# A change to a kernel

A Trainium2 kernel in Tile for eight cores. Each change is traced through the code before it is run; then its result is given, and at the end why.

## The inputs

From the reference program:

~~~python
kernel_name = 'mk_cond_resid_d4_seqx_r4_ec006d'
~~~

The reference program's inputs, by name, type and shape, before any split over the cores:

~~~text
x: bfloat16 [2, 1024, 256]
cond_1024: bfloat16 [2, 256]
L0_cond_Wx: bfloat16 [256, 256]
L0_cond_Wh: bfloat16 [256, 256]
L0_cond_b: bfloat16 [256]
L1_cond_Wx: bfloat16 [256, 1024]
L1_cond_Wh: bfloat16 [256, 1024]
L1_cond_b: bfloat16 [1024]
L2_cond_Wx: bfloat16 [256, 256]
L2_cond_Wh: bfloat16 [256, 256]
L2_cond_b: bfloat16 [256]
L3_cond_Wx: bfloat16 [256, 1024]
L3_cond_Wh: bfloat16 [256, 1024]
L3_cond_b: bfloat16 [1024]
~~~

## The kernel

This version passes the check below.

~~~python
from concourse import mybir
import concourse.bass as bass
from concourse.masks import make_identity
ACT = mybir.ActivationFunctionType
OP = mybir.AluOpType
BF = mybir.dt.bfloat16
F32 = mybir.dt.float32
EN = mybir.EngineType
N = 280
HALO = 32
SHIFT = N - HALO
PASSES = {0: (4, 4, 4, 4), 2: (5, 5, 5)}
NP = {l: len(p) for l, p in PASSES.items()}
HALVES = {0: (0, 1), 2: (1,)}
NS = 4
TOL = 2.0 ** -5
RMS = 2.0 ** -6
NBS = (140, 140)
OFF = (0, NBS[0])
NB = N // 2
def input_shard_spec():
    return {}
class Graph:
    LAT = {("PE", "ACT"): 197, ("PE", "DVE"): 197, ("PE", "POOL"): 200, ("PE", "PE"): 0,
           ("ACT", "ACT"): 77, ("ACT", "DVE"): 150, ("ACT", "PE"): 174, ("ACT", "POOL"): 180,
           ("DVE", "ACT"): 128, ("DVE", "DVE"): 127, ("DVE", "PE"): 149, ("DVE", "POOL"): 155,
           ("POOL", "ACT"): 130, ("POOL", "DVE"): 78, ("POOL", "PE"): 100, ("POOL", "POOL"): 60}
    def __init__(self):
        self.ops = []
        self.tag = None
    def add(self, eng, dur, deps, fn, tail=0):
        op = [eng, dur, [d for d in deps if d is not None], fn, [], self.tag, len(self.ops), tail]
        self.ops.append(op)
        return op
    def topological(self):
        users, left, out = [[] for _ in self.ops], [], []
        for op in self.ops:
            left.append(len(op[2]) + len(op[4]))
            for d in op[2] + op[4]:
                users[d[6]].append(op)
        todo = [op for op in self.ops if not left[op[6]]]
        while todo:
            op = todo.pop()
            out.append(op)
            for u in users[op[6]]:
                left[u[6]] -= 1
                if not left[u[6]]:
                    todo.append(u)
        assert len(out) == len(self.ops)
        return out
    def chain(self, items):
        last = {}
        for _, op in sorted(items, key=lambda i: i[0]):
            if op[0] in last:
                op[4].append(last[op[0]])
            last[op[0]] = op
    def priorities(self):
        prio = [0.0] * len(self.ops)
        for op in reversed(self.topological()):
            prio[op[6]] += op[1]
            for d in op[2]:
                prio[d[6]] = max(prio[d[6]], prio[op[6]] + self.LAT[d[0], op[0]])
            for d in op[4]:
                prio[d[6]] = max(prio[d[6]], prio[op[6]])
        return prio
    def order(self, prio):
        users = [[] for _ in self.ops]
        left = [len(op[2]) + len(op[4]) for op in self.ops]
        for op in self.ops:
            for d in op[2]:
                users[d[6]].append((op, self.LAT[d[0], op[0]]))
            for d in op[4]:
                users[d[6]].append((op, 0))
        ready = [0.0] * len(self.ops)
        free = {e: 0.0 for e in ("PE", "ACT", "DVE", "POOL")}
        avail = [op for op in self.ops if not left[op[6]]]
        order = []
        while avail:
            best = min(avail, key=lambda op: (max(ready[op[6]], free[op[0]]), -prio[op[6]]))
            t0 = max(ready[best[6]], free[best[0]])
            avail.remove(best)
            order.append((t0, len(order), best))
            free[best[0]] = t0 + best[1]
            for u, lat in users[best[6]]:
                ready[u[6]] = max(ready[u[6]], t0 + best[1] + lat)
                left[u[6]] -= 1
                if not left[u[6]]:
                    avail.append(u)
        assert len(order) == len(self.ops)
        self.total = max(t0 + op[1] for t0, _, op in order)
        return sorted(order, key=lambda o: o[:2])
    def emit(self, filler):
        pe = 0.0
        for t, _, op in self.order(self.priorities()):
            if op[0] == "PE":
                n = min(3, int(0.45 * (t - pe) / 72))
                if n:
                    filler(n)
                pe = t + op[1]
            op[3]()
def sequential(tc, ins, out, pairs, ident, ones, sb, ps):
    nc = tc.nc
    xs = sb.tile([128, 2, 2048], BF, name="xs")
    xsb = xs[:].rearrange("p k (b t) -> p k b t", b=2)
    xin = sb.tile([128, 256], BF, name="xin")
    h = sb.tile([128, 2, 2], BF, name="hs")
    h0 = sb.tile([128, 2, 2], BF, name="hs0")
    c = sb.tile([128, 2, 2], F32, name="cs")
    S = sb.tile([128, 6, 2], F32, name="Ss")
    T = sb.tile([128, 2, 2], F32, name="Ts")
    xr = ins["x"].rearrange("b t d -> (b t) d")
    def psum(dt):
        t = ps.tile([128, 2, NB], dt, name="sq", tag="rnn")
        return t[:].rearrange("p a b -> p (a b)")
    with tc.For_i(0, 2048, 128) as i:
        nc.sync.dma_start(out=xin[:], in_=xr[bass.ds(i, 128), :])
        tp = psum(BF)
        for k in range(2):
            nc.tensor.transpose(tp[:, k * 128:(k + 1) * 128], xin[:, k * 128:(k + 1) * 128], ident[:])
            nc.vector.tensor_copy(xs[:, k, bass.ds(i, 128)], tp[:, k * 128:(k + 1) * 128])
    nc.sync.dma_start(out=xin[0:2, :], in_=ins["cond_1024"][:, :])
    tp = psum(BF)
    for k in range(2):
        nc.tensor.transpose(tp[:, 0:2], xin[0:2, k * 128:(k + 1) * 128], ident[0:2, 0:2])
        nc.vector.tensor_copy(h0[:, k, :], tp[:, 0:2])
    w = {}
    for key, t in pairs.items():
        w[key] = sb.tile([128] + list(t.shape[2:]), BF, name=f"{key[0]}{key[1]}now")
    with tc.For_i(0, 2, 1) as pair:
        for key, t in pairs.items():
            src = t[:, bass.ds(pair, 1)]
            if key[0] == "b":
                nc.vector.tensor_copy(w[key][:], src.rearrange("p o g -> p (o g)"))
            else:
                nc.vector.tensor_copy(w[key][:], src.rearrange("p o k g -> p (o k) g"))
        for r in range(2):
            M = 2 if r == 0 else 8
            nc.vector.tensor_copy(h[:], h0[:])
            nc.vector.memset(c[:], 0.0)
            with tc.For_i(0, 1024, 1) as t:
                G = psum(F32)
                for m in range(M):
                    o = G[:, 2 * m:2 * m + 2]
                    sl = slice(m * 128, (m + 1) * 128)
                    for k in range(2):
                        nc.tensor.matmul(o, w["Wx", r][:, k, sl], xsb[:, k, :, bass.ds(t, 1)], start=(k == 0), stop=False)
                        nc.tensor.matmul(o, w["Wh", r][:, k, sl], h[:, k, :], start=False, stop=False)
                    nc.tensor.matmul(o, w["b", r][:, sl], ones[:, 0:2], start=False, stop=True)
                if M == 2:
                    nc.scalar.activation(h[:].rearrange("p a b -> p (a b)"), G[:, 0:4], ACT.Tanh)
                else:
                    nc.scalar.activation(S[:].rearrange("p a b -> p (a b)"), G[:, 0:12], ACT.Sigmoid)
                    nc.scalar.activation(T[:].rearrange("p a b -> p (a b)"), G[:, 12:16], ACT.Tanh)
                    nc.vector.tensor_tensor(c[:], S[:, 2:4], c[:], OP.mult)
                    nc.vector.tensor_tensor(T[:], S[:, 0:2], T[:], OP.mult)
                    nc.vector.tensor_tensor(c[:], c[:], T[:], OP.add)
                    nc.scalar.activation(T[:], c[:], ACT.Tanh)
                    nc.vector.tensor_tensor(h[:], S[:, 4:6], T[:], OP.mult)
                xt = xsb[:, :, :, bass.ds(t, 1)].rearrange("p k b o -> p k (b o)")
                nc.vector.tensor_tensor(xt, xt, h[:], OP.add)
    orows = out.rearrange("b t d -> (b t) d")
    with tc.For_i(0, 2048, 128) as i:
        tp = psum(BF)
        for k in range(2):
            nc.tensor.transpose(tp[:, k * 128:(k + 1) * 128], xs[:, k, bass.ds(i, 128)], ident[:])
        nc.vector.tensor_copy(xin[:], tp[:, 0:256])
        nc.sync.dma_start(out=orows[bass.ds(i, 128), :], in_=xin[:])
def kernel(tc, ins, outs):
    nc = tc.nc
    out = outs[0]
    with tc.sbuf_pool(name="sb", bufs=1) as sb, \
         tc.sbuf_pool(name="wk", bufs=2) as wk, \
         tc.psum_pool(name="psl", bufs=1) as psl, \
         tc.psum_pool(name="psr", bufs=2) as psr:
        W = {}
        Bs = {}
        pairs = {}
        for r, G in ((0, 256), (1, 1024)):
            for nm in ("Wx", "Wh"):
                pairs[nm, r] = t = sb.tile([128, 2, 2, G], BF, name=f"{nm}{r}")
                W[nm, r], W[nm, r + 2] = t[:, 0], t[:, 1]
            pairs["b", r] = t = sb.tile([128, 2, G], BF, name=f"b{r}")
            Bs[r], Bs[r + 2] = t[:, 0], t[:, 1]
        def load(eng, nm, l):
            if nm == "b":
                eng.dma_start(out=Bs[l][0:1, :], in_=ins[f"L{l}_cond_b"].rearrange("(o g) -> o g", o=1))
            else:
                eng.dma_start(out=W[nm, l], in_=ins[f"L{l}_cond_{nm}"].rearrange("(k p) g -> p k g", p=128))
        ones = sb.tile([128, 256], BF, name="ones")
        nc.vector.memset(ones[:], 1.0)
        for l in range(4):
            nc.vector.memset(Bs[l], 0.0)
        load(nc.scalar, "Wx", 0)
        cpid = nc.scalar.partition_id()
        pid = nc.sync.partition_id()
        row = (pid // 4) * 1024 + (pid % 4) * SHIFT
        xrows = ins["x"].rearrange("b t d -> (b t) d")
        Q = N // 4
        xn = sb.tile([Q, 4, 256], BF, name="xn")
        cn = sb.tile([1, 256], BF, name="cn")
        nc.sync.dma_start(out=xn[:], in_=xrows[bass.ds(row, N), :].rearrange("(p r) d -> p r d", r=4))
        nc.scalar.dma_start(out=cn[:], in_=ins["cond_1024"][bass.ds(cpid // 4, 1), :])
        load(nc.scalar, "Wh", 0)
        load(nc.sync, "b", 0)
        for l in range(1, 4):
            for nm in ("Wx", "b", "Wh"):
                load(nc.sync, nm, l)
        warm = sb.tile([128, 2], F32, name="warm")
        nc.scalar.activation(warm[:, 0:1], ones[:, 0:1], ACT.Sigmoid)
        nc.scalar.activation(warm[:, 1:2], ones[:, 0:1], ACT.Tanh)
        ident = sb.tile([128, 128], BF, name="ident")
        make_identity(nc, ident[:])
        GB = [[psl.tile([128, 512], F32, name=f"G{B}{q}") for q in range(3)] for B in range(2)]
        zero = sb.tile([128, 128], BF, name="zero")
        nc.gpsimd.memset(zero[:], 0.0)
        def gs(B, m):
            return GB[B][0 if m < 3 else 1 if m < 6 else 2][:, (m % 3) * NBS[B]:(m % 3 + 1) * NBS[B]]
        def mm(o, w, m, x, start, stop):
            nc.tensor.matmul(o, w[:, m * 128:(m + 1) * 128], x, start=start, stop=stop, skip_group_check=True)
        def filler(n):
            for _ in range(n):
                nc.tensor.matmul(GB[0][2][:, 340:340 + NB], zero[:], ones[:, 0:NB], start=False, stop=False, skip_group_check=True)
        wt = psr.tile([128, 2, 256], F32, name="wt", tag="rnn")
        for _ in range(36):
            nc.tensor.matmul(wt[:, 0, 0:NB], ones[:, 0:128], ones[:, 0:NB], start=True, stop=True, skip_group_check=True)
        nc.tensor.matmul(GB[0][2][:, 340:340 + NB], zero[:], ones[:, 0:NB], start=True, stop=False, skip_group_check=True)
        x0 = sb.tile([128, 2, N], BF, name="x0")
        xv = x0[:].rearrange("p k (q r) -> p k r q", r=4)
        for k in range(2):
            tp = psr.tile([128, 4, Q], BF, name="tp", tag="rnn")
            for r in range(4):
                nc.tensor.transpose(tp[:, r, :], xn[:, r, k * 128:(k + 1) * 128], ident[0:Q, 0:Q])
            (nc.vector.tensor_copy if k == 0 else nc.scalar.copy)(xv[:, k], tp[:])
        tc_ = psr.tile([128, 2, 2], BF, name="tc", tag="rnn")
        for k in range(2):
            nc.tensor.transpose(tc_[:, k, 0:1], cn[:, k * 128:(k + 1) * 128], ident[0:1, 0:1])
        cond = sb.tile([128, 2, 1], BF, name="cond")
        nc.vector.tensor_copy(cond[:], tc_[:, :, 0:1])
        bcol = {}
        def bcol_mm(l):
            for m in range(2):
                mm(GB[0][2][:, 500 + l + m:501 + l + m], Bs[l], m, ones[:, 0:1], False, False)
        def bcol_copy(l):
            nc.vector.tensor_copy(bcol[l][:], GB[0][2][:, 500 + l:502 + l])
        for l in (0, 2):
            bcol[l] = sb.tile([128, 2], F32, name=f"bcol{l}")
        bcol_mm(0)
        bcol_copy(0)
        hr = {}
        for l in (0, 2):
            for p in range(NP[l]):
                t = sb.tile([128, 2, N + 1], BF, name=f"h{l}_{p}")
                nc.gpsimd.tensor_copy(t[:, :, 0:1], cond[:])
                hr[l, p] = t
        dhs = {}
        for q in range(3):
            for B in range(2):
                t = sb.tile([128, 2, NBS[B] + 1], BF, name=f"dh{B}_{q}")
                if B == 0:
                    if q == 2:
                        nc.gpsimd.tensor_copy(t[:, :, 0:1], cond[:])
                    else:
                        nc.gpsimd.memset(t[:, :, 0:1], 0.0)
                dhs[B, q] = t
        def dhof(B, s):
            return dhs[B, s % 2 if s else 2]
        g = Graph()
        def blk(B):
            return slice(OFF[B], OFF[B] + NBS[B])
        BIDX = {0: 0, 1: 1, 2: 2, 3: 3, 5: 4, 7: 5}
        stat = sb.tile([128, 32], F32, name="stat")
        RES = 24
        ends = []
        def bound(i, which, ap, deps, eng="POOL"):
            o = 2 * BIDX[i] + (0 if which == "start" else 12)
            q = g.add(eng, 130 if eng == "POOL" else 75, deps, lambda: (nc.gpsimd if eng == "POOL" else nc.vector).tensor_copy(
                stat[:, o:o + 2].rearrange("p (a n) -> p a n", n=1), ap()))
            ends.append(q)
            return q
        def addop(eng, t, B, in0, in1, op, deps, prio_dur=None):
            e = nc.vector if eng == "DVE" else nc.gpsimd
            return g.add(eng, 69 + NBS[B] / 0.96 if eng == "DVE" else 95 + 4.04 * NBS[B], deps,
                         lambda: e.tensor_tensor(t[:, :, blk(B)], in0(), in1(), op))
        def rnn(l, xin):
            Wx, Wh = W["Wx", l], W["Wh", l]
            ends_, groups = [], []
            lastp = None
            for p, (xt, xd) in enumerate(xin):
                L = PASSES[l][p]
                halves = p in HALVES[l]
                cuts = (0, L) if halves else (0, 2, L) if L < 8 else (0, 4, L)
                ends_.append([])
                for part in range(2 if halves else 1):
                    c0 = OFF[part] if halves else 0
                    nch = (NBS[part] if halves else N) // L
                    c1 = c0 + nch * L
                    A = None
                    for a, z in zip(cuts, cuts[1:]):
                        cell = {}
                        n = (z - a) * nch
                        own = halves and l == 0 and p == 0
                        def pre(m, xt=xt, cell=cell, a=a, z=z, n=n, L=L, c0=c0, c1=c1, part=part, own=own):
                            if m == 0:
                                cell["G"] = GB[1][part][:, 0:2 * n].rearrange("p (m n) -> p m n", m=2) if own else \
                                    psr.tile([128, 2, 256], F32, name="G", tag="rnn")
                            o = cell["G"][:, m, 0:n].rearrange("p (r c) -> p r c", r=z - a)
                            for k in range(2):
                                xs = xt[:, k, c0:c1].rearrange("p (c r) -> p r c", r=L)[:, a:z, :]
                                mm(o, Wx[:, k], m, xs, m == 0 and k == 0, False)
                        P = []
                        for m in range(2):
                            P.append(g.add("PE", 2 * max(26, n / 1.94),
                                           (xd[part:part + 1] if halves else xd) + P +
                                           (groups[-2] if len(groups) > 1 and not own else []),
                                           lambda m=m, f=pre: f(m)))
                            if m == 0 and not own:
                                if lastp:
                                    P[0][2].append(lastp)
                                lastp = P[0]
                        for r in range(a, z):
                            def rec(k, ms, p=p, r=r, cell=cell, a=a, L=L, c0=c0, c1=c1, nch=nch):
                                src = hr[l, p if r else p - 1][:, k, c0 + r:c1:L]
                                for m in ms:
                                    mm(cell["G"][:, m, (r - a) * nch:(r - a + 1) * nch], Wh[:, k], m, src, False, k == 1)
                            def act(m, p=p, r=r, cell=cell, a=a, L=L, c0=c0, c1=c1, nch=nch):
                                nc.scalar.activation(hr[l, p][:, m, c0 + 1 + r:c1 + 1:L],
                                                     cell["G"][:, m, (r - a) * nch:(r - a + 1) * nch], ACT.Tanh,
                                                     bias=bcol[l][:, m:m + 1])
                            Rr = P
                            if p or r:
                                d = max(26, nch / 1.94)
                                before = [A] if r else ends_[p - 1][:part + 1] if halves else ends_[p - 1]
                                R0 = g.add("PE", 2 * d, P + [o[0] for o in before], lambda f=rec: f(0, (0, 1)))
                                R1 = g.add("PE", d, [R0] + [o[1] for o in before], lambda f=rec: f(1, (0,)))
                                R2 = g.add("PE", d, [R0] + [o[1] for o in before], lambda f=rec: f(1, (1,)))
                                Rr = [R1, R2]
                            A = [g.add("ACT", 50 + 0.836 * nch, [Rr[m]], lambda m=m, f=act: f(m)) for m in range(2)]
                        if own:
                            gfree.append(A)
                        else:
                            groups.append(A)
                    ends_[p].append(A)
                if not halves:
                    ends_[p].append(A)
            return ends_
        def residual(col, a, b, deps, n, eng="POOL", of=None):
            cell = {}
            def sub():
                cell["t"] = sb.tile([128, 2, n // 2], BF, name=f"res{col}")
                cell["v"] = cell["t"][:, :, 0:n // 2]
                e = nc.vector if eng == "DVE" else nc.gpsimd
                e.tensor_tensor(cell["v"], a(), b(), OP.subtract)
            def sq():
                v = cell["v"]
                nc.vector.tensor_tensor_reduce(v, v, v, 1.0 / ((of or n) * RMS * RMS), 0.0, OP.mult, OP.add, stat[:, col:col + 1])
            q = g.add(eng, 95 + 2 * n if eng == "POOL" else 70 + n / 1.92, deps, sub)
            ends.append(g.add("DVE", 70 + n, [q], sq))
            return q
        def hblk(t, B):
            return t[:, :, 1 + OFF[B]:1 + OFF[B] + NBS[B]]
        PHASE = {"k0T": (-.055, .648), "k0S0": (-.104, .718), "k0S1": (.082, .817), "k1T": (0, .686), "k1S0": (.033, .768),
                 "k1S1": (.131, .866), "T": (.101, .828), "S0": (.177, .904), "S1": (.416, 1.012), "V0": (.325, 1.052),
                 "V1": (.363, 1.09), "c0": (.44, 1.129), "c1": (.646, 1.236), "t0": (.566, 1.304), "t1": (.772, 1.378),
                 "h0": (.737, 1.42), "h1": (.868, 1.55), "d0": (.81, 1.588), "d1": (.941, 1.626)}
        ORD = ((6, 7), (0, 1, 2), (3, 4, 5))
        prev_last = [[], []]
        gfree = []
        slots = {}
        def use(key, writers, readers=()):
            v = [list(writers), list(readers)]
            slots.setdefault(key, []).append(v)
            return v
        def close():
            for uses in slots.values():
                for old, new in zip(uses, uses[1:]):
                    for wr in new[0]:
                        wr[2] += [o for o in old[0] + old[1] if o is not wr and o not in wr[2]]
        def lstm(l, xparts, sweeps, change):
            Wx, Wh, b = W["Wx", l], W["Wh", l], Bs[l]
            ops_out = {}
            base = 0 if l == 1 else NS
            pe = [n / 1.944 for n in NBS]
            pre = [[], []]
            for B in range(2):
                for q, ms in enumerate(ORD):
                    last = list(prev_last[B][q]) if prev_last[B] else []
                    for m in ms:
                        last = [g.add("PE", pe[B], last, lambda B=B, m=m: mm(gs(B, m), b, m, ones[:, 0:NBS[B]], m % 3 == 0, False))]
                    for f, d in xparts:
                        for m in ms:
                            for k in range(2):
                                last = [g.add("PE", pe[B], d[B] + last, lambda B=B, m=m, k=k, f=f: mm(gs(B, m), Wx[:, k], m, f(B, k), False, False))]
                    pre[B].append(last[0])
            cyc = []
            st = [{}, {}]
            edge = {}
            ho = [None, None]
            cc = [None, None]
            cprev = [None, None]
            for s in range(sweeps):
                for B in range(2):
                    e = st[B]
                    if B == 0:
                        eold = e.get("w")
                    g.tag = (l, s, B)
                    w = {}
                    gate = pre[B]
                    dxg = [None] * 3
                    if s in change:
                        if B == 0:
                            dxt = sb.tile([128, 2, N], BF, name=f"dx{l}_{s}")
                        in0, in1, dd = change[s](B)
                        D = addop("DVE", dxt, B, in0, in1, OP.subtract, dd)
                        dxg = []
                        for ms, a in zip(ORD, e["acts"]):
                            lastp = D
                            for k in range(2):
                                lastp = g.add("PE", pe[B] * len(ms), [lastp, a], lambda ms=ms, k=k, B=B, dxt=dxt: [
                                    mm(gs(B, m), Wx[:, k], m, dxt[:, k, blk(B)], False, False) for m in ms])
                            dxg.append(lastp)
                    if s > 0:
                        dt_ = dhof(B, s - 1)
                        k0 = [g.add("PE", pe[B] * len(ms), [e["dh"][0], edge[s - 1] if B else None, a], lambda B=B, dt_=dt_, ms=ms: [
                            mm(gs(B, m), Wh[:, 0], m, dt_[:, 0, 0:NBS[B]], False, False) for m in ms]) for ms, a in zip(ORD, e["acts"])]
                        cyc += [(s + PHASE["k0" + q][B], o) for q, o in zip(("T", "S0", "S1"), k0)]
                        gate = [g.add("PE", pe[B] * len(ms), [lk, e["dh"][1]], lambda B=B, dt_=dt_, ms=ms: [
                            mm(gs(B, m), Wh[:, 1], m, dt_[:, 1, 0:NBS[B]], False, True) for m in ms]) for ms, lk in zip(ORD, k0)]
                    if s > 0:
                        cyc += [(s + PHASE["k1" + q][B], o) for q, o in zip(("T", "S0", "S1"), gate)]
                        e["w"]["used"][1].extend(k0 + gate)
                        if B == 1:
                            eold["usee"][1].extend(k0 + gate)
                    nb = NBS[B]
                    def get(w, key, shape, dt, B=B):
                        if key not in w:
                            w[key] = wk.tile(shape, dt, name=key, tag=f"{key}{B}")
                        return w[key]
                    def aT(B=B, w=w, get=get, nb=nb):
                        nc.scalar.activation(get(w, "T", [128, 2, nb], BF)[:].rearrange("p a n -> p (a n)"),
                                             GB[B][2][:, 0:2 * nb], ACT.Tanh)
                    def aS(q, B=B, w=w, get=get, nb=nb):
                        nc.scalar.activation(get(w, "S", [128, 6, nb], BF)[:, 3 * q:3 * q + 3].rearrange("p a n -> p (a n)"),
                                             GB[B][q][:, 0:3 * nb], ACT.Sigmoid)
                    T = g.add("ACT", 50 + 1.672 * nb, [gate[0], dxg[0]], aT)
                    S0 = g.add("ACT", 50 + 2.508 * nb, [gate[1], dxg[1]], lambda f=aS: f(0))
                    S1 = g.add("ACT", 50 + 2.508 * nb, [gate[2], dxg[2]], lambda f=aS: f(1))
                    e["acts"] = [T, S0, S1]
                    cyc += [(s + PHASE[q][B], o) for q, o in zip(("T", "S0", "S1"), e["acts"])]
                    def fv(j, w=w, get=get, nb=nb):
                        nc.vector.tensor_tensor(get(w, "v", [128, 2, nb], BF)[:, j], w["S"][:, j], w["T"][:, j], OP.mult)
                    def fscan(j, B=B, w=w, get=get, nb=nb):
                        c = get(w, "c", [128, 2, nb], F32)
                        init = 0.0 if B == 0 else w["w0"]["c"][:, j, NBS[0] - 1:NBS[0]]
                        nc.vector.tensor_tensor_scan(c[:, j], w["S"][:, 2 + j], w["v"][:, j], init, OP.mult, OP.add)
                    def fth(j, w=w, get=get, nb=nb):
                        nc.scalar.activation(get(w, "th", [128, 2, nb], BF)[:, j], w["c"][:, j], ACT.Tanh)
                    def fhn(j, B=B, s=s, w=w, get=get, nb=nb):
                        if s == 0:
                            w["h"] = dhof(B, 0)[:, :, 1:nb + 1]
                        nc.vector.tensor_tensor(get(w, "h", [128, 2, nb], BF)[:, j], w["S"][:, 4 + j], w["th"][:, j], OP.mult)
                    def fdh(j, B=B, w=w, s=s, ow=e.get("ow"), nb=nb):
                        d = dhof(B, s)[:, j, 1:nb + 1]
                        nc.vector.tensor_tensor(d, w["h"][:, j], ow["h"][:, j], OP.subtract)
                    sc, th, hn, dh, vs = [], [], [], [], []
                    def keep(nm, j, o):
                        cyc.append((s + PHASE[nm + str(j)][B], o))
                    for j in range(2):
                        V = g.add("DVE", 69 + nb / 1.92, [T, S0], lambda j=j, f=fv: f(j))
                        keep("V", j, V)
                        vs.append(V)
                        dep = [V, S0 if j == 0 else S1]
                        if B == 1:
                            dep.append(st[0]["sc"][j])
                        sc.append(g.add("DVE", 50 + 2.08 * nb + 60 * B, dep, lambda j=j, f=fscan: f(j)))
                        th.append(g.add("ACT", 93 + 0.836 * nb, [sc[j]], lambda j=j, f=fth: f(j)))
                        keep("c", j, sc[j])
                        keep("t", j, th[j])
                    if B == 1:
                        w["w0"] = st[0]["wcur"]
                    for j in range(2):
                        hn.append(g.add("DVE", 69 + nb / 1.92, [th[j], S1], lambda j=j, f=fhn: f(j)))
                        keep("h", j, hn[j])
                    if s == 0:
                        dh = hn
                    elif s < sweeps - 1:
                        for j in range(2):
                            dh.append(g.add("DVE", 69 + nb / 1.92, [hn[j]] + e.get("mmr", []), lambda j=j, f=fdh: f(j)))
                            keep("d", j, dh[j])
                    else:
                        ow = e["ow"]
                        rs = residual(RES + l - 1 + B, lambda w=w: w["h"][:], lambda ow=ow: ow["h"][:], hn, 2 * NBS[B],
                                      eng="POOL" if l == 1 or B == 0 else "DVE")
                        which, col = ("start", HALO - 1) if B == 0 else ("end", nb - 1)
                        be = "POOL" if l == 1 or B == 0 else "DVE"
                        bh = bound(l, which, lambda w=w, col=col: w["h"][:, :, col:col + 1], hn, be)
                        bc = bound(l + 4, which, lambda w=w, col=col: w["c"][:, :, col:col + 1], sc, be)
                    e["sc"] = sc
                    e["wcur"] = w
                    e["ow"] = w
                    e["dh"] = dh
                    e["hn"] = hn
                    ops_out[s, B] = (w, hn)
                    i = (base + s) % 2
                    dn = s % 2 if s else 2
                    if s:
                        w["use"] = use(("h", B, (base // NS * (NS - 1) + s - 1) % 2), hn, dh)
                        e["use"][1].extend(dh)
                    w["usec"] = use(("c", B, i), sc, th)
                    if B == 1:
                        st[0]["w"]["usec"][1].extend(sc)
                    use(("S", B, i), [S0, S1], hn + sc + vs)
                    use(("T", B, i), [T], vs)
                    use(("th", B, i), th, hn)
                    use(("v", B, i), vs, sc)
                    if s < sweeps - 1:
                        w["used"] = use(("dh", B, dn), dh)
                        if s == 0:
                            w["use"] = w["used"]
                    if s == sweeps - 1:
                        w["use"][1].extend([rs, bh])
                        e["use"][1].append(rs)
                        w["usec"][1].append(bc)
                    e["use"] = w["use"]
                    e["w"] = w
                    if s < sweeps - 1:
                        if B == 0:
                            edge[s] = g.add("POOL", 130, dh, lambda s=s: nc.gpsimd.tensor_copy(
                                dhof(1, s)[:, :, 0:1], dhof(0, s)[:, :, NBS[0]:NBS[0] + 1]))
                            w["used"][1].append(edge[s])
                            w["usee"] = use(("edge", dn), [edge[s]])
                g.tag = None
                prev_last[0] = [[o] for o in st[0]["acts"]]
                prev_last[1] = [[o] for o in st[1]["acts"]]
            g.chain(cyc)
            return ops_out
        def stream(nm, base, hid, eng="DVE"):
            t = sb.tile([128, 2, N], BF, name=nm)
            ops = []
            for B in range(2):
                f, d, u = hid(B)
                ops.append(addop(eng, t, B, lambda B=B: base[0][:, :, blk(B)], f, OP.add, [base[1][B]] + d))
                if u is not None:
                    u[1].append(ops[-1])
            return t, ops
        def of_pass(l, p, acts):
            return lambda B: (lambda: hblk(hr[l, p], B), acts[p][B], None)
        def of_sweep(o, s):
            return lambda B: (lambda: o[s, B][0]["h"][:], o[s, B][1], o[s, B][0]["use"])
        xin = (x0, [None, None])
        a0 = rnn(0, [(x0, [])] * NP[0])
        if HALVES[0]:
            prev_last[1] = [[]] + gfree
        x1 = stream("x1", xin, of_pass(0, NP[0] - 1, a0), "POOL")
        def chunks(l, a):
            pe = NP[l] - 1
            L = PASSES[l][pe]
            residual(RES + 4 + l // 2, lambda: hr[l, pe][:, :, L:N:L], lambda: hr[l, pe - 1][:, :, L:N:L], a[pe][0] + a[pe][1],
                     2 * (N // L - 1), of=2 * N)
            bound(l, "start", lambda: hr[l, pe][:, :, HALO:HALO + 1], a[pe][0] + a[pe][1])
            bound(l, "end", lambda: hr[l, pe][:, :, N:N + 1], a[pe][0] + a[pe][1])
        chunks(0, a0)
        x1a = stream("x1a", xin, of_pass(0, 1, a0))
        o1 = lstm(1, [(lambda B, k: x1a[0][:, k, blk(B)], [[x1a[1][0]], [x1a[1][1]]])], NS,
                  {2: lambda B: (lambda: hblk(hr[0, NP[0] - 1], B), lambda: hblk(hr[0, 1], B), a0[NP[0] - 1][B])})
        x2 = {s: stream(f"x2_{s}", x1, of_sweep(o1, s), "DVE" if s == NS - 1 else "DVE") for s in range(1, NS)}
        bm = g.add("PE", 60, [o1[0, 0][1][0]], lambda: bcol_mm(2))
        bc = g.add("DVE", 70, [bm], lambda: bcol_copy(2))
        a2 = rnn(2, [(x2[s][0], x2[s][1] + ([bc] if s == 1 else [])) for s in range(1, NS)])
        chunks(2, a2)
        xe, ae = x2[NS - 1], NP[2] - 1
        x3a = stream("x3a", x2[NS - 2], of_pass(2, ae - 1, a2), "DVE")
        y3 = sb.tile([128, 2, N], BF, name="y3")
        y3o = [addop("POOL", y3, B, lambda B=B: x3a[0][:, :, blk(B)], lambda B=B: xe[0][:, :, blk(B)], OP.subtract,
                     [x3a[1][B], xe[1][B]]) for B in range(2)]
        x3 = stream("x3", xe, of_pass(2, ae, a2), "POOL")
        o3 = lstm(3, [(lambda B, k: x3a[0][:, k, blk(B)], [[x3a[1][0]], [x3a[1][1]]])], NS,
                  {2: lambda B: (lambda: hblk(hr[2, ae], B), lambda: y3[:, :, blk(B)], a2[ae][B] + [y3o[B]])})
        R2 = [n // 2 for n in NBS]
        mine = [sb.tile([R2[B], 2, 256], BF, name=f"mine{B}") for B in range(2)]
        nc.gpsimd.memset(stat[:, 30:32], 0.0)
        copied = []
        for B in range(2):
            cell = {}
            def xsrc(k, j, B=B):
                return x3[0][:, k, OFF[B] + j:OFF[B] + NBS[B]:2]
            def hsrc(k, j, B=B):
                return o3[NS - 1, B][0]["h"][:, k, j:NBS[B]:2]
            def ftr(src, k, first, last, cell=cell, B=B):
                for j in range(2):
                    if first:
                        cell[j] = psr.tile([128, 256], F32, name="tp2", tag="rnn")
                    nc.tensor.matmul(cell[j][0:R2[B], k * 128:(k + 1) * 128], src(k, j), ident[:], start=first, stop=last,
                                     skip_group_check=True)
            dx = [x3[1][B]]
            dh = [[o3[NS - 1, B][1][k]] for k in range(2)]
            lx = o3[NS - 2, B][1][0]
            dx = dx + copied
            for k in range(2):
                lx = g.add("PE", 132, dx + [lx], lambda f=ftr, s=xsrc, k=k: f(s, k, k == 0, False))
            for k in range(2):
                lx = g.add("PE", 132, dh[k] + [lx], lambda f=ftr, s=hsrc, k=k: f(s, k, False, k == 1))
            def fcp(j, eng, cell=cell, B=B):
                eng(mine[B][:, j, :], cell[j][0:R2[B], :])
            copied = [g.add("DVE", 331, [lx], lambda f=fcp: f(0, nc.vector.tensor_copy), 3600 - 1600 * B)]
            copied.append(g.add("ACT", 265, [lx], lambda f=fcp: f(1, nc.scalar.copy), 3600 - 1600 * B))
        close()
        with tc.manual_schedule(engines={EN.PE, EN.Activation, EN.DVE, EN.Pool}):
            g.emit(filler)
        every = [sb.tile([R2[B], 8, 512], BF, name=f"every{B}") for B in range(2)]
        stats = sb.tile([128, 8, 32], F32, name="stats")
        with tc.collective(replica_groups=[list(range(8))], shared_outs=[every[0][:], every[1][:], stats[:]], sems=3) as cc:
            recv = cc.sems
            for i, (d, m) in enumerate(((every[0][:], mine[0][:].rearrange("p a d -> p (a d)")),
                                        (every[1][:], mine[1][:].rearrange("p a d -> p (a d)")), (stats[:], stat[:]))):
                cc.remote_dma_broadcast_einops(d, m, remote_sem=recv[i], repeat="R p f -> S p R f")
            cc.wait_inc(recv[0], 16, acquire=[every[0][:]])
            cc.wait_inc(recv[1], 16, acquire=[every[1][:]])
            cc.wait_inc(recv[2], 16, acquire=[stats[:]])
        H2 = HALO // 2
        for b in range(2):
            eng = nc.sync if b == 0 else nc.scalar
            rows = out[b, HALO:1024, :].rearrange("(q u r) d -> u q (r d)", u=SHIFT // 2, r=2)
            eng.dma_start(out=out[b, 0:HALO, :].rearrange("(u r) d -> u (r d)", r=2), in_=every[0][0:H2, 4 * b, :])
            eng.dma_start(out=rows[0:R2[0] - H2], in_=every[0][H2:R2[0], 4 * b:4 * b + 4, :])
            eng.dma_start(out=rows[R2[0] - H2:R2[0] + R2[1] - H2], in_=every[1][:, 4 * b:4 * b + 4, :])
        NCK = 72 + 64
        sv = stats[:].rearrange("p (b q) f -> p b q f", b=2)
        ok = sb.tile([128, NCK], F32, name="ok")
        okb = ok[:, 0:72].rearrange("p (b q f) -> p b q f", b=2, q=3)
        d1 = sb.tile([128, 72], F32, name="d1")
        d1v = d1[:].rearrange("p (b q f) -> p b q f", b=2, q=3)
        d2 = sb.tile([128, 72], F32, name="d2")
        for b in range(2):
            nc.vector.tensor_tensor(d1v[:, b], sv[:, b, 1:4, 0:12], sv[:, b, 0:3, 12:24], OP.subtract)
            nc.vector.tensor_tensor(okb[:, b], sv[:, b, 1:4, 0:12], sv[:, b, 1:4, 0:12], OP.mult)
        nc.vector.tensor_scalar(ok[:, 0:72], ok[:, 0:72], 1.0, TOL * TOL, OP.max, OP.mult)
        nc.vector.tensor_tensor(d2[:], d1[:], d1[:], OP.mult)
        nc.vector.tensor_tensor(ok[:, 0:72], d2[:], ok[:, 0:72], OP.is_le)
        nc.vector.tensor_scalar(ok[:, 72:NCK].rearrange("p (r f) -> p r f", r=8), stats[:, :, RES:RES + 8], 1.0, None, OP.is_le)
        okm = sb.tile([128, 1], F32, name="okm")
        nc.vector.tensor_reduce(okm[:], ok[:], mybir.AxisListType.X, OP.min)
        okf = sb.tile([128, 1], BF, name="okf")
        nc.vector.tensor_copy(okf[:], okm[:])
        vt = psr.tile([128, 2, NB], F32, name="vt", tag="rnn")
        nc.tensor.matmul(vt[0:1, 0, 0:1], okf[:], ones[:, 0:1], start=True, stop=True)
        bad = sb.tile([1, 1], mybir.dt.int32, name="bad")
        nc.vector.tensor_scalar(bad[:], vt[0:1, 0, 0:1], 127.5, None, OP.is_lt)
        flag = nc.values_load(bad[:], min_val=0, max_val=1)
        with tc.If(flag):
            sequential(tc, ins, out, pairs, ident, ones, sb, psr)
~~~

## The check

Each version is built for the chip and then run in the instruction-level simulator with its race detector on. The run must end, and the outputs must be finite and agree with the reference within bounds. A version can fail by a data race, a semaphore race, a deadlock, NaN or inf, wrong values, a read of memory that it has not written, or a refusal by the build. The simulator fills memory that was never written with NaN and refuses most reads of bytes that still belong to an earlier tile. Tile gives a tile its slot at its first write; tiles of one tag take their slots in the order in which the code first writes them, while other ready work may be reordered; a deadlock over slots is found when the kernel is built.

## Change 1, to the kernel above

~~~diff
--- before.py
+++ after.py
@@ -226,26 +226,21 @@
         nc.tensor.matmul(GB[0][2][:, 340:340 + NB], zero[:], ones[:, 0:NB], start=True, stop=False, skip_group_check=True)
         x0 = sb.tile([128, 2, N], BF, name="x0")
         xv = x0[:].rearrange("p k (q r) -> p k r q", r=4)
+        tps = []
         for k in range(2):
             tp = psr.tile([128, 4, Q], BF, name="tp", tag="rnn")
             for r in range(4):
                 nc.tensor.transpose(tp[:, r, :], xn[:, r, k * 128:(k + 1) * 128], ident[0:Q, 0:Q])
-            (nc.vector.tensor_copy if k == 0 else nc.scalar.copy)(xv[:, k], tp[:])
+            tps.append(tp)
+        for c in range(2):
+            half = slice(c * Q // 2, (c + 1) * Q // 2)
+            nc.vector.tensor_copy(xv[:, 0, :, half], tps[0][:, :, half])
+            nc.scalar.copy(xv[:, 1, :, half], tps[1][:, :, half])
         tc_ = psr.tile([128, 2, 2], BF, name="tc", tag="rnn")
         for k in range(2):
             nc.tensor.transpose(tc_[:, k, 0:1], cn[:, k * 128:(k + 1) * 128], ident[0:1, 0:1])
         cond = sb.tile([128, 2, 1], BF, name="cond")
         nc.vector.tensor_copy(cond[:], tc_[:, :, 0:1])
-        bcol = {}
-        def bcol_mm(l):
-            for m in range(2):
-                mm(GB[0][2][:, 500 + l + m:501 + l + m], Bs[l], m, ones[:, 0:1], False, False)
-        def bcol_copy(l):
-            nc.vector.tensor_copy(bcol[l][:], GB[0][2][:, 500 + l:502 + l])
-        for l in (0, 2):
-            bcol[l] = sb.tile([128, 2], F32, name=f"bcol{l}")
-        bcol_mm(0)
-        bcol_copy(0)
         hr = {}
         for l in (0, 2):
             for p in range(NP[l]):
@@ -268,7 +263,7 @@
         def blk(B):
             return slice(OFF[B], OFF[B] + NBS[B])
         BIDX = {0: 0, 1: 1, 2: 2, 3: 3, 5: 4, 7: 5}
-        stat = sb.tile([128, 32], F32, name="stat")
+        stat = sb.tile([128, 32], BF, name="stat")
         RES = 24
         ends = []
         def bound(i, which, ap, deps, eng="POOL"):
@@ -282,7 +277,7 @@
             return g.add(eng, 69 + NBS[B] / 0.96 if eng == "DVE" else 95 + 4.04 * NBS[B], deps,
                          lambda: e.tensor_tensor(t[:, :, blk(B)], in0(), in1(), op))
         def rnn(l, xin):
-            Wx, Wh = W["Wx", l], W["Wh", l]
+            Wx, Wh, b = W["Wx", l], W["Wh", l], Bs[l]
             ends_, groups = [], []
             lastp = None
             for p, (xt, xd) in enumerate(xin):
@@ -307,34 +302,31 @@
                             for k in range(2):
                                 xs = xt[:, k, c0:c1].rearrange("p (c r) -> p r c", r=L)[:, a:z, :]
                                 mm(o, Wx[:, k], m, xs, m == 0 and k == 0, False)
-                        P = []
+                            mm(cell["G"][:, m, 0:n], b, m, ones[:, 0:n], False, False)
+                        P = None
                         for m in range(2):
-                            P.append(g.add("PE", 2 * max(26, n / 1.94),
-                                           (xd[part:part + 1] if halves else xd) + P +
-                                           (groups[-2] if len(groups) > 1 and not own else []),
-                                           lambda m=m, f=pre: f(m)))
+                            P = g.add("PE", 3 * max(30, n / 1.94),
+                                      (xd[part:part + 1] if halves else xd) + [P] + ([groups[-2]] if len(groups) > 1 and not own else []),
+                                      lambda m=m, f=pre: f(m))
                             if m == 0 and not own:
                                 if lastp:
-                                    P[0][2].append(lastp)
-                                lastp = P[0]
+                                    P[2].append(lastp)
+                                lastp = P
                         for r in range(a, z):
-                            def rec(k, ms, p=p, r=r, cell=cell, a=a, L=L, c0=c0, c1=c1, nch=nch):
-                                src = hr[l, p if r else p - 1][:, k, c0 + r:c1:L]
-                                for m in ms:
-                                    mm(cell["G"][:, m, (r - a) * nch:(r - a + 1) * nch], Wh[:, k], m, src, False, k == 1)
-                            def act(m, p=p, r=r, cell=cell, a=a, L=L, c0=c0, c1=c1, nch=nch):
-                                nc.scalar.activation(hr[l, p][:, m, c0 + 1 + r:c1 + 1:L],
-                                                     cell["G"][:, m, (r - a) * nch:(r - a + 1) * nch], ACT.Tanh,
-                                                     bias=bcol[l][:, m:m + 1])
+                            def rec(p=p, r=r, cell=cell, a=a, L=L, c0=c0, c1=c1, nch=nch):
+                                for k in range(2):
+                                    for m in range(2):
+                                        src = hr[l, p if r else p - 1][:, k, c0 + r:c1:L]
+                                        mm(cell["G"][:, m, (r - a) * nch:(r - a + 1) * nch], Wh[:, k], m, src, False,
+                                           k == 1 and m == 1)
+                            def act(p=p, r=r, cell=cell, a=a, L=L, c0=c0, c1=c1, nch=nch):
+                                nc.scalar.activation(hr[l, p][:, :, c0 + 1 + r:c1 + 1:L],
+                                                     cell["G"][:, :, (r - a) * nch:(r - a + 1) * nch], ACT.Tanh)
                             Rr = P
                             if p or r:
-                                d = max(26, nch / 1.94)
-                                before = [A] if r else ends_[p - 1][:part + 1] if halves else ends_[p - 1]
-                                R0 = g.add("PE", 2 * d, P + [o[0] for o in before], lambda f=rec: f(0, (0, 1)))
-                                R1 = g.add("PE", d, [R0] + [o[1] for o in before], lambda f=rec: f(1, (0,)))
-                                R2 = g.add("PE", d, [R0] + [o[1] for o in before], lambda f=rec: f(1, (1,)))
-                                Rr = [R1, R2]
-                            A = [g.add("ACT", 50 + 0.836 * nch, [Rr[m]], lambda m=m, f=act: f(m)) for m in range(2)]
+                                Rr = g.add("PE", 4 * max(26, nch / 1.94),
+                                           [P] + ([A] if r else ends_[p - 1][:part + 1] if halves else ends_[p - 1]), rec)
+                            A = g.add("ACT", 50 + 1.68 * nch, [Rr], act)
                         if own:
                             gfree.append(A)
                         else:
@@ -383,7 +375,7 @@
             pre = [[], []]
             for B in range(2):
                 for q, ms in enumerate(ORD):
-                    last = list(prev_last[B][q]) if prev_last[B] else []
+                    last = prev_last[B][q:q + 1]
                     for m in ms:
                         last = [g.add("PE", pe[B], last, lambda B=B, m=m: mm(gs(B, m), b, m, ones[:, 0:NBS[B]], m % 3 == 0, False))]
                     for f, d in xparts:
@@ -529,8 +521,8 @@
                             w["used"][1].append(edge[s])
                             w["usee"] = use(("edge", dn), [edge[s]])
                 g.tag = None
-                prev_last[0] = [[o] for o in st[0]["acts"]]
-                prev_last[1] = [[o] for o in st[1]["acts"]]
+                prev_last[0] = st[0]["acts"]
+                prev_last[1] = st[1]["acts"]
             g.chain(cyc)
             return ops_out
         def stream(nm, base, hid, eng="DVE"):
@@ -543,29 +535,27 @@
                     u[1].append(ops[-1])
             return t, ops
         def of_pass(l, p, acts):
-            return lambda B: (lambda: hblk(hr[l, p], B), acts[p][B], None)
+            return lambda B: (lambda: hblk(hr[l, p], B), [acts[p][B]], None)
         def of_sweep(o, s):
             return lambda B: (lambda: o[s, B][0]["h"][:], o[s, B][1], o[s, B][0]["use"])
         xin = (x0, [None, None])
         a0 = rnn(0, [(x0, [])] * NP[0])
         if HALVES[0]:
-            prev_last[1] = [[]] + gfree
+            prev_last[1] = [None] + gfree
         x1 = stream("x1", xin, of_pass(0, NP[0] - 1, a0), "POOL")
         def chunks(l, a):
             pe = NP[l] - 1
             L = PASSES[l][pe]
-            residual(RES + 4 + l // 2, lambda: hr[l, pe][:, :, L:N:L], lambda: hr[l, pe - 1][:, :, L:N:L], a[pe][0] + a[pe][1],
+            residual(RES + 4 + l // 2, lambda: hr[l, pe][:, :, L:N:L], lambda: hr[l, pe - 1][:, :, L:N:L], a[pe],
                      2 * (N // L - 1), of=2 * N)
-            bound(l, "start", lambda: hr[l, pe][:, :, HALO:HALO + 1], a[pe][0] + a[pe][1])
-            bound(l, "end", lambda: hr[l, pe][:, :, N:N + 1], a[pe][0] + a[pe][1])
+            bound(l, "start", lambda: hr[l, pe][:, :, HALO:HALO + 1], a[pe])
+            bound(l, "end", lambda: hr[l, pe][:, :, N:N + 1], a[pe])
         chunks(0, a0)
         x1a = stream("x1a", xin, of_pass(0, 1, a0))
         o1 = lstm(1, [(lambda B, k: x1a[0][:, k, blk(B)], [[x1a[1][0]], [x1a[1][1]]])], NS,
-                  {2: lambda B: (lambda: hblk(hr[0, NP[0] - 1], B), lambda: hblk(hr[0, 1], B), a0[NP[0] - 1][B])})
+                  {2: lambda B: (lambda: hblk(hr[0, NP[0] - 1], B), lambda: hblk(hr[0, 1], B), [a0[NP[0] - 1][B]])})
         x2 = {s: stream(f"x2_{s}", x1, of_sweep(o1, s), "DVE" if s == NS - 1 else "DVE") for s in range(1, NS)}
-        bm = g.add("PE", 60, [o1[0, 0][1][0]], lambda: bcol_mm(2))
-        bc = g.add("DVE", 70, [bm], lambda: bcol_copy(2))
-        a2 = rnn(2, [(x2[s][0], x2[s][1] + ([bc] if s == 1 else [])) for s in range(1, NS)])
+        a2 = rnn(2, [x2[s] for s in range(1, NS)])
         chunks(2, a2)
         xe, ae = x2[NS - 1], NP[2] - 1
         x3a = stream("x3a", x2[NS - 2], of_pass(2, ae - 1, a2), "DVE")
@@ -574,7 +564,7 @@
                      [x3a[1][B], xe[1][B]]) for B in range(2)]
         x3 = stream("x3", xe, of_pass(2, ae, a2), "POOL")
         o3 = lstm(3, [(lambda B, k: x3a[0][:, k, blk(B)], [[x3a[1][0]], [x3a[1][1]]])], NS,
-                  {2: lambda B: (lambda: hblk(hr[2, ae], B), lambda: y3[:, :, blk(B)], a2[ae][B] + [y3o[B]])})
+                  {2: lambda B: (lambda: hblk(hr[2, ae], B), lambda: y3[:, :, blk(B)], [a2[ae][B], y3o[B]])})
         R2 = [n // 2 for n in NBS]
         mine = [sb.tile([R2[B], 2, 256], BF, name=f"mine{B}") for B in range(2)]
         nc.gpsimd.memset(stat[:, 30:32], 0.0)
@@ -607,7 +597,7 @@
         with tc.manual_schedule(engines={EN.PE, EN.Activation, EN.DVE, EN.Pool}):
             g.emit(filler)
         every = [sb.tile([R2[B], 8, 512], BF, name=f"every{B}") for B in range(2)]
-        stats = sb.tile([128, 8, 32], F32, name="stats")
+        stats = sb.tile([128, 8, 32], BF, name="stats")
         with tc.collective(replica_groups=[list(range(8))], shared_outs=[every[0][:], every[1][:], stats[:]], sems=3) as cc:
             recv = cc.sems
             for i, (d, m) in enumerate(((every[0][:], mine[0][:].rearrange("p a d -> p (a d)")),
~~~

### Trace

1. Hunks in order.
 - x0 load: both `tp` tiles are kept in `tps`, and each is copied out in two column halves. Touches tag "rnn" in `psr` and tile `x0`.
 - `bcol`, `bcol_mm`, `bcol_copy` removed: columns 500–503 of GB[0][2] are no longer used.
 - `stat` becomes BF, and later `stats` too.
 - `rnn`: `b = Bs[l]`; a bias matmul in `pre`; P becomes one op; `rec` is one op of four matmuls; `act` is one activation over both m, without bias.
 - `lstm`: `prev_last` holds ops instead of lists of ops.
 - Callers: `of_pass`, `chunks`, `change` and `a2` are adapted to single ops, and `bm`/`bc` are gone.

2. x0 copies. Q = 70, so `half` is 0:35 and then 35:70. `xv[:, 0, :, half]` is [128, 4, 35], as is `tps[0][:, :, half]`. The two halves cover 70 columns and r covers 4, so all 280 columns of both k are written. The second half starts 70 bytes into each run, a 2-byte-aligned bf16 read. The Trainium skill's PSUM page says such reads return the right values on both engines.

3. Slots of tag "rnn", bufs=2. First writes come in the order `wt`, tp0, tp1, `tc`. `wt` takes one slot and tp0 the other; tp1 waits for `wt`, whose last accessor is the 36th matmul. Can holding both tp tiles close a cycle? The copies of tp0 and tp1 need only the transposes, and `tc` takes a slot that one of them frees, so it waits for tp0's two vector copies or tp1's two scalar copies. No tile waits on a later one. Vector reads tp0's bank while scalar reads tp1's; a tile is padded to a bank, so they never share one.

4. Bias in `pre`. `mm(cell["G"][:, m, 0:n], b, m, ones[:, 0:n], False, False)` uses `b[:, m*128:(m+1)*128]`, a [128,128] weight, with `Bs[l]` of width 256 for l = 0 and 2. Rows 1–127 come from `nc.vector.memset(Bs[l], 0.0)` and row 0 from `load(..., "b", l)`, both issued before the graph, so the product is bias × 1 in every column. Values of n: layer 0 halves 4·35 = 140; layer 0 full, 2·70 = 140; layer 2 full (cuts 0, 2, 5; nch 56) 112 and 168; layer 2 half 5·28 = 140. All are at most 256, the width of `ones` and of a G row. In `rnn` no other `b` exists.

5. Written bits. In `pre(0)` the first matmul has start at `m == 0 and k == 0`, which clears the whole bank's bits. k = 1 and the bias then add to m = 0's columns. For m = 1, k = 0 finds clear bits and overwrites; k = 1 and the bias add. Can m = 1 precede m = 0? The second P has `[P]` among its deps, so no. Own tiles use GB[1][0] and GB[1][1], one bank per part, so one part's start does not clear the other. `rec` adds with start False after `[P]`. Its stop flag is now only on the last matmul; stop has no effect on the hardware by the PSUM page, and `skip_group_check=True` is on `mm`. The p = 0, r = 0 activation reads after `pre` with no stop at all, in the old text as well as the new.

6. `act` shapes. The output `hr[l, p][:, :, c0+1+r:c1+1:L]` is [128, 2, nch], and the input `cell["G"][:, :, ...]` is also [128, 2, nch]. Largest index: c1 = 280, r = L−1, column 280 of 281. tanh(G) now includes the bias inside G, as the old `bias=` argument did.

7. Dependencies through layer 0. p = 0, part 0, r = 0: `Rr = P`, A = act on [P]. r = 1: `rec` on [P, A], reading columns 1, 5, …, just written by r = 0. r = 3 last; `gfree.append(A)`. p = 1, part 1, r = 0: `ends_[0][:2]` gives both last acts; columns 140, 144, … include column 140, which part 0 wrote at its r = 3. p = 2, full: `ends_[1]` has two ops. Chunk a = 2 begins with `[A]` from r = 1. Every list concatenation is list + list: `[P]`, `[A]`, a slice of `ends_`, `[groups[-2]]`. `[P]` with P None is filtered in `add` by `if d is not None`. `P[2].append(lastp)` reaches the deps slot of the op.

8. G slots. groups in layer 0: p1 part 0, p1 part 1, p2 chunk 0, and so on. p2 chunk 0 depends on groups[-2], that is p1 part 0's last act, which now covers both m and follows all earlier r by the rec chain. So the act that frees the slot is emitted before the next tile's first matmul. `lastp` still chains the first writes. Layer 2's first tiles depend on x2[1], which depends on x1 and so on layer 0's final acts.

9. Callers. `prev_last[1] = [None] + gfree`; `prev_last[B][q:q+1]` gives [None], [gfree0], [gfree1] for banks 2, 0, 1, matching ORD (6,7), (0,1,2), (3,4,5). After layer 1, the slices give [T], [S0], [S1]. With `[]`, the slice is `[]`. `of_pass` wraps `[acts[p][B]]`; `a[pe]` is [A, A] for a full pass, and duplicates are counted and decremented alike in `topological` and `order`. `change` gets lists. `[x2[s] for s ...]` unpacks as (tile, ops). No call of `bcol_mm` or `bcol_copy` remains.

10. Removing `bcol` from GB[0][2]: columns 500–503 had no other reader. `filler` still writes 340:480 after the initial start matmul, and the LSTM reads only 0:280 of that bank.

11. `stat` in BF. Writers: `bound` copies (POOL or DVE, bf16 or fp32 source, cast on write), the memset of 30:32, and `tensor_tensor_reduce(..., OP.add, stat[:, col:col+1])`. Columns 0–23, 24–29 and 30–31 are all still written. The broadcast copies BF to BF, 64 bytes per partition per core, so no cast arises. Is the BF accumulator output refused? The elementwise output `v` of that instruction is already BF; only the accumulator's destination narrows. The Trainium skill's page on scalar operands names int32 as the rejected accumulator dtype and does not mention bf16. A builder check on low-precision accumulation would bite here; the printed lines do not show one, so this stays a residual risk.

12. Values after rounding. bf16 keeps 8 significant bits, so a boundary value shifts by at most 2^-9 relative, against TOL = 2^-5. Residuals compare with 1.0, where a flip needs a value within rounding of 1. Even a flip to `bad` runs `sequential`, which recomputes the output. `d1`, `ok`, `d2` remain F32 outputs, `d1` and `ok` of BF inputs, legal on the vector engine in SBUF.

13. Weighing. Emission order, slots, bits and shapes close in steps 3 to 9. The riskiest new access among the data paths is the fused `act` reading both m of G, closed by `Rr = g.add("PE", ..., [P] + ...)`, whose single op contains all four matmuls. What stays open is only a possible build refusal of the BF accumulator column in step 11, for which no rule is in evidence. The forecast is that the version builds, runs and agrees with the reference.

Verdict before the run: it passes the check (chance of passing: 80 in 100).

### Result

The version was refused by the build.

~~~text
ValueError: Not accumulating in float32! This might be a precision bug. Fix or silence `with nc.allow_low_precision(reason=...):`
~~~

## Trying a fix

Step 11 found this fault: the message's `Not accumulating in float32!` fits the reduce in `sq`, whose sum goes to BF `stat`. The sum needs an F32 destination, then a cast copy that keeps `stat` BF. The only other printed reduction output, `okm`, is already F32.

~~~diff
--- before.py
+++ after.py
@@ -265,4 +265,5 @@
         BIDX = {0: 0, 1: 1, 2: 2, 3: 3, 5: 4, 7: 5}
         stat = sb.tile([128, 32], BF, name="stat")
+        racc = sb.tile([128, 8], F32, name="racc")
         RES = 24
         ends = []
@@ -345,5 +346,7 @@
             def sq():
                 v = cell["v"]
-                nc.vector.tensor_tensor_reduce(v, v, v, 1.0 / ((of or n) * RMS * RMS), 0.0, OP.mult, OP.add, stat[:, col:col + 1])
+                acc = racc[:, col - RES:col - RES + 1]
+                nc.vector.tensor_tensor_reduce(v, v, v, 1.0 / ((of or n) * RMS * RMS), 0.0, OP.mult, OP.add, acc)
+                nc.vector.tensor_copy(stat[:, col:col + 1], acc)
             q = g.add(eng, 95 + 2 * n if eng == "POOL" else 70 + n / 1.92, deps, sub)
             ends.append(g.add("DVE", 70 + n, [q], sq))
~~~

The six calls use columns 24 to 29, so `racc` columns 0 to 5 are each written once and then copied; columns 6 and 7 are never read. Tile orders the copy after the reduce, and `ends` needs nothing further since both sit in one graph op. `racc` adds 32 bytes per partition, less than `stat` and `stats` gave up. The remaining risk is a later fault in the fused `rnn` code or in the BF broadcast, which this build never reached. Chance of passing: 85 in 100.

The patched version passed the check.

The run confirms that an F32 accumulator output lifts the refusal and that the BF `stat` and `stats` then pass; it was not made on a chip. The patch cures the fault, at the price of `racc` and six small copies, which the `70 + n` given for `sq` leaves out. The forecast's "which this build never reached" is false of layer 0's fused `rnn` code: every `sq` depends on its last activations.

## Why change 1 failed

The deciding rule comes from the build: a `tensor_tensor_reduce` that accumulates with add must write its sum in float32 unless the code opens `nc.allow_low_precision`, and the printed code never does. The element output `v` was BF in the passing kernel too; F32 `stat` protected the sum there. `bound` and the memset of `stat[:, 30:32]` also write the tile but accumulate nothing, so BF is allowed for them.

On a chip. The build refuses this version, so no program exists and nothing reaches a chip.

The trace in hindsight. Step 11 went wrong. It asked "Is the BF accumulator output refused?" and noted that "only the accumulator's destination narrows", then left the matter as "a residual risk" because the skill page names int32 and "the printed lines do not show" a builder check. A check that is not in view was treated as near-safety, although "a refusal by the build" is among the listed failures. Step 13 repeated the doubt and still forecast a pass.

Step 12 weighed bf16 rounding against `TOL`; that bears on values, which the refused version never produces. Its bound is also wrong by a factor of two: with 8 significant bits, rounding to nearest can shift a value by up to 2^-8 relative, not 2^-9, which is still well below `TOL`. The patched version keeps that rounding in `stat` and agrees with the reference.

Step 5 says the first activation reads with no stop "in the old text as well as the new", which is true but bears on no fault shown here.

To carry over. When a change narrows a tile's dtype, list every instruction that writes it and check whether any of them is a `tensor_tensor_reduce` that accumulates into it with add; such a destination must stay float32 unless the code opens `nc.allow_low_precision`.
